# A change to a kernel

A Trainium2 kernel in raw Bass. Each change is traced through the code before it is run; then its result is given, and at the end why.

## The inputs

The reference program's inputs, by name, type and shape:

~~~text
x: float32 [12500, 64]
src: int32 [400000]
dst: int32 [400000]
edge_attr_64: float32 [400000, 64]
edge_type_8: int32 [400000]
node_type_4: int32 [12500]
L0_gnn_W1: float32 [128, 64]
L0_gnn_b1: float32 [64]
L0_gnn_W2: float32 [64, 64]
L0_gnn_b2: float32 [64]
L1_gnn_u: float32 [128, 64]
L1_gnn_W1: float32 [192, 64]
L1_gnn_b1: float32 [64]
L1_gnn_W2: float32 [64, 64]
L1_gnn_b2: float32 [64]
L2_gnn_W_gc: float32 [64, 3]
L2_gnn_b_gc: float32 [1, 3]
L2_gnn_W_lin: float32 [64, 64]
L2_gnn_b_lin: float32 [64]
L3_gnn_Wk: float32 [4, 64, 64]
L3_gnn_Wq: float32 [4, 64, 64]
L3_gnn_Wv: float32 [4, 64, 64]
L3_gnn_Wa: float32 [4, 64, 64]
L3_gnn_rel_att: float32 [4, 8, 16, 16]
L3_gnn_rel_msg: float32 [4, 8, 16, 16]
L3_gnn_rel_pri: float32 [4, 8]
~~~

## The kernel

This version passes the check below. Parts that the changes do not touch are left out, as marked.

~~~python
from contextlib import ExitStack
import concourse.bass as bass
from concourse import mybir
P = 128
SUB = 5
KS = 5
COLS = SUB * KS
F = 64
NB = 7
H, HD, ET, NTY = 4, 16, 8, 4
HR = HD + 1
ROW3 = H * (HR + 1)
AGW = F + 1
LN_EPS = 1e-5
FAR = 1.0e30
SKIP = 1.0e6
F32 = mybir.dt.float32
BF16 = mybir.dt.bfloat16
I32 = mybir.dt.int32
U8 = mybir.dt.uint8
ALU = mybir.AluOpType
ACT = mybir.ActivationFunctionType
AX = mybir.AxisListType.X
def spread(ap, n):
    return ap.unsqueeze(len(ap.shape)).broadcast_to([*ap.shape, n])
def spread_mid(ap, n):
    return ap.unsqueeze(1).broadcast_to([ap.shape[0], n, ap.shape[1]])
def rows(table, index):
    return bass.IndirectOffsetOnAxis(ap=index, axis=0)
class Link:
    def __init__(self, eng, sem, base):
        self.eng, self.sem, self.base, self.n = eng, sem, base, 0
    def __call__(self, ins):
        ins.then_inc(self.sem, 1)
        self.n += 1
        self.eng.wait_ge(self.sem, self.base + self.n)
def gnn_program(nc, x, src, dst, attr, etype, ntype, w, out):
    N, E = x.shape[0], src.shape[0]
    J = E // P
    CL = J // SUB
    T = J // COLS
    NG = T * KS
    NC = P * SUB
    NT = -(-N // P)
    NP = NT * P
    NBAT = NT // NB
    LAST = N - (NT - 1) * P
    assert E == P * SUB * CL and T * KS == CL and T % 2 == 1 and NT % NB == 0 and NBAT % 2 == 0 and NBAT >= 4
    AGR = NP + P
    def scratch(name, shape, dt=F32):
        return nc.dram_tensor(name, shape, dt, kind="Internal").ap()
# ... lines 52 to 64 left out
    def chains(d):
        return d.rearrange("(p s i) f -> p s (i f)", p=P, s=SUB)
    def node_tiles(d):
        return d.rearrange("(t p) f -> p t f", p=P)
    with ExitStack() as ctx, ExitStack() as ctx_a, ExitStack() as ctx_e, ExitStack() as ctx_l:
        def sb(name, shape, dt=F32, stack=ctx):
            return stack.enter_context(nc.sbuf_tensor(name, shape, dt))
        def sem(name):
            return ctx.enter_context(nc.semaphore(name))
        pair = [ctx.enter_context(nc.psum_tensor(f"pair{i}", [P, 1024], F32)) for i in range(2)]
        bank = [ctx.enter_context(nc.psum_tensor(f"bank{i}", [P, 512], F32)) for i in range(4)]
# ... lines 76 to 125 left out
        A = ctx_a
# ... lines 127 to 140 left out
        L = ctx_l
# ... lines 142 to 147 left out
        before = [sb(f"before{i}", [P, SUB, P], BF16, A) for i in range(2)]
# ... lines 149 to 175 left out
        EDG = ctx_e
# ... lines 177 to 218 left out
        d_t1, d_q, d_pr, d_ar, d_mp, d_m, d_dm, d_ex, d_wm, d_ta, d_acc, d_st = [
            sem("d_" + n) for n in ("keep", "side", "prod", "score", "open", "max", "diff", "exp", "wmsg",
                                    "decay", "acc", "staged")]
        g_in = {c: [sem(f"{c}_gat{i}") for i in range(KS)] for c in "bcd"}
        e_in = {c: [sem(f"{c}_side_in{i}") for i in range(2)] for c in "bd"}
        r_out = {c: [sem(f"{c}_run_out{i}") for i in range(2)] for c in "bcd"}
# ... lines 225 to 238 left out
        def run_view(tp, width):
            return run_sb[tp][:, :, 0:KS * width].rearrange("p s (k f) -> p s k f", f=width)
        ZR = 9
        AFL = AGR // P * AGW
        AGG_Z = 16 * SUB * -(-AFL // (COLS * F))
        def sides(t, tp):
            return t * 8 + (16 if tp == 0 else 8)
        def loop(eng, *bounds):
            return nc.Fori(*bounds, engines=(eng.engine,), hint_back_edge=True)
        def each_iteration(eng, body):
            body(0, 0, True)
            with loop(eng, 1, T - 1, 2) as t:
                body(t, 1, False)
                body(t + 1, 0, False)
        wide = lambda v: v.rearrange("(a n) -> a n", a=1).partition_broadcast(P).rearrange("p a n -> p (a n)")
        col = lambda v: v.rearrange("(n a) -> n a", a=1)
        W1, W2 = w["L0_gnn_W1"], w["L0_gnn_W2"]
        loads = [
            (w_ab[:, 0, :], W1[0:F, :]), (w_ab[:, 1, :], W1[F:2 * F, :]),
            (w2_0[0:F, 0, :], W2), (w2_0[F:P, 1, :], W2),
            (b1_0[:], wide(w["L0_gnn_b1"])), (b2_0[:], wide(w["L0_gnn_b2"])),
            (w1_1[:], w["L1_gnn_W1"][0:2 * F, :]), (w1u_1[:], w["L1_gnn_W1"][2 * F:3 * F, :]),
            (u_col[:], col(w["L1_gnn_u"][0])), (b1_1[:], col(w["L1_gnn_b1"])),
            (w2_1[:], w["L1_gnn_W2"]), (b2_1[:], wide(w["L1_gnn_b2"])),
            (w_2[:, 0:F], w["L2_W_lin_T"]), (w_2[:, F:F + 3], w["L2_gnn_W_gc"]),
            (bgc[:], wide(w["L2_gnn_b_gc"][0])), (blin[:], wide(w["L2_gnn_b_lin"])),
        ]
        for ty in range(NTY):
            for i, n in enumerate(("k", "v", "q")):
                loads.append((w_kvq[ty % 2 * F:ty % 2 * F + F, ty // 2, i * F:(i + 1) * F], w[f"L3_gnn_W{n}"][ty]))
            loads.append((w_a3[:, ty, :], w["L3_gnn_Wa"][ty]))
        for h in range(H):
            hs = slice(h * HD, (h + 1) * HD)
            loads.append((rat[hs, :, hs], w["L3_rel_att_T"][h]))
            loads.append((w_rel[F + h * HD:F + (h + 1) * HD, :, F + h * HD:F + (h + 1) * HD],
                          w["L3_gnn_rel_msg"][h].rearrange("e d o -> d e o")))
        loads.append((pri[:], w["L3_gnn_rel_pri"].rearrange("(a h) e -> a h e", a=1).partition_broadcast(F)
                      .rearrange("p a h e -> p (a h) e")))
        W_IN = 16 * len(loads)
        block = ctx.enter_context(nc.Block())
        @block.sync
        def _(sp):
            ids = lambda v: v.rearrange("(p s i) -> p s i", p=P, s=SUB)
            sp.dma_start(dst_i[:], ids(dst)).then_inc(ids_in, 16)
            sp.wait_ge(zeroed, ZR)
            sp.dma_start(src_i[:, :, 0:CL], ids(src)).then_inc(ids_in, 16)
            sp.dma_start(t_idx[:, :, 0:CL], ids(etype)).then_inc(ids_in, 16)
            sp.dma_start(x_sb[:, 0:NT - 1, :], node_tiles(x[0:N - LAST, :])).then_inc(x_in, 16)
            sp.dma_start(x_sb[0:LAST, NT - 1, :], x[N - LAST:N, :]).then_inc(x_in, 16)
            with nc.allow_non_contiguous_dma("small index rows"):
                sp.dma_start(nt_i[:, 0:NT - 1], ntype[0:N - LAST].rearrange("(t p) -> p t", p=P)).then_inc(x_in, 16)
                sp.dma_start(nt_i[0:LAST, NT - 1:NT], ntype[N - LAST:N].rearrange("(p a) -> p a", a=1)).then_inc(x_in, 16)
                dv = dst.rearrange("(q i) -> q i", i=CL)
                sp.dma_start(joins_i[0:1, 0, :], dv[:, 0:1].rearrange("q a -> a q")).then_inc(oob_in, 16)
                sp.dma_start(joins_i[0:1, 1, :], dv[:, CL - 1:CL].rearrange("q a -> a q")).then_inc(oob_in, 16)
            with nc.allow_non_contiguous_dma("weights"):
                for d, s in loads:
                    sp.dma_start(d, s).then_inc(w_in, 16)
            for r in range(SUB):
                flat = agg_d[r].rearrange("(p a) f -> p (a f)", p=P)
                for o in range(0, flat.shape[1], COLS * F):
                    n = min(COLS * F, flat.shape[1] - o)
                    sp.dma_start(flat[:, o:o + n], zeros[:, 0:n]).then_inc(agg_z, 16)
            with loop(sp, 0, NBAT - 1, 2) as b:
                for i in range(2):
                    sp.wait_ge(l_b, b + (i + 1))
                    sp.dma_start(node_tiles(tab_b)[:, bass.ds((b + i) * NB, NB), :], bst[i][:]).then_inc(l_out[i], 16)
            sp.wait_ge(l_a, NBAT + 1)
            sp.dma_start(node_tiles(tab_a), side[:]).then_inc(l_ao, 16)
            def load_attr(t, tp, first):
                if not first:
                    sp.wait_ge(a_red, t * KS - KS + 1)
                sp.dma_start(at[tp][:].rearrange("p s k f -> p s (k f)"),
                             chains(attr)[:, :, bass.ds(t * (KS * F), KS * F)]).then_inc(a_ld[tp], 16)
            each_iteration(sp, load_attr)
            def first_out(n):
                sp.wait_ge(fr, 16 * SUB * (n + 1))
                sp.dma_start(chains(starts_d)[:, :, 0:F], first_rows[:]).then_inc(fr_w, 16)
                sp.wait_ge(fr_w, 16 * (n + 1))
            sp.wait_ge(scat, 16 * NT)
            first_out(0)
            def edge_io(c, side_done, run_done, run_d, width, with_side):
                def load(t, tp):
                    sp.dma_start(edge0[tp][:].rearrange("p s k f -> p s (k f)"),
                                 chains(starts_d)[:, :, bass.ds(t * (KS * F), KS * F)]).then_inc(e_in[c][tp], 16)
                def store(t, tp):
                    sp.dma_start(chains(run_d)[:, :, bass.ds(t * (KS * width), KS * width)],
                                 run_view(tp, width).rearrange("p s k f -> p s (k f)")).then_inc(r_out[c][tp], 16)
                def body(t, tp):
                    if with_side:
                        sp.wait_ge(side_done, t * KS)
                        load(t + 1, 1 - tp)
                    sp.wait_ge(run_done, t * KS)
                    store(t - 1, 1 - tp)
                if with_side:
                    load(0, 0)
                    load(1, 1)
                with loop(sp, 1, T - 3, 2) as t:
                    body(t, 1)
                    body(t + 1, 0)
                body(T - 2, 1)
                sp.wait_ge(run_done, (T - 1) * KS)
                store(T - 2, 1)
                sp.wait_ge(run_done, T * KS)
                store(T - 1, 0)
                for tp in range(2):
                    sp.wait_ge(r_out[c][tp], 16 + 16 * ((T + 1 - tp) // 2))
            def carry_out(n, car, width):
                sp.wait_ge(k_row, n + 1)
                sp.dma_start(car[0:NC, :].rearrange("(c p) f -> p c f", p=P), full[:, :, 0:width]).then_inc(k_out, 16)
                sp.dma_start(car[NC:NC + 1, :], neutral[0:1, 0:width]).then_inc(k_out, 16)
            edge_io("b", b_a, b_s, run0, F, True)
            carry_out(0, car0, F)
            def agg_in(b, bp):
                for r in range(SUB):
                    sp.dma_start(ac[bp][:, r, :, :], node_tiles(agg_d[r][0:NP, :])[:, bass.ds(b * NB, NB), :]
                                 ).then_inc(n_ac[bp], 16)
            def table_out(c, b, table):
                sp.wait_ge(n_use[c], b + 1)
                sp.dma_start(node_tiles(table)[:, bass.ds(b * NB, NB), :], x_sb[:, bass.ds(b * NB, NB), :]
                             ).then_inc(n_out[c], 16)
            for r in range(SUB):
                sp.wait_ge(a_sc[r], 16 * NG)
            agg_in(0, 0)
            agg_in(1, 1)
            with loop(sp, 0, NBAT - 3, 2) as b:
                for i in range(2):
                    table_out("1", b + i, tab_x2)
                    agg_in(b + i + 2, i)
            for b in range(NBAT - 2, NBAT):
                table_out("1", b, tab_x2)
            edge_io("c", None, c_s, run2, F, False)
            carry_out(1, car2, F)
            t_rows = tab_t.rearrange("(t p e) f -> p t (e f)", p=P, e=ET)
            with loop(sp, 0, NT - 1, 2) as n:
                for i in range(2):
                    sp.wait_ge(ta3, n * 2 + (2 * i + 4))
                    sp.dma_start(t_rows[:, bass.ds(n + i, 1), :], trow[i][:].rearrange("p e f -> p (e f)").unsqueeze(1)
                                 ).then_inc(t_o[i], 16)
            sp.wait_ge(tq, NT)
            sp.dma_start(node_tiles(tab_q), side[:]).then_inc(n_out["2"], 16)
            sp.wait_ge(scat, 2 * 16 * NT)
            first_out(1)
            edge_io("d", d_q, d_acc, run3, ROW3, True)
            carry_out(2, car3, ROW3)
            sp.wait_ge(n_use["3"], NBAT)
            sp.dma_start(node_tiles(out[0:N - LAST, :]), x_sb[:, 0:NT - 1, :]).then_inc(o_out, 16)
            sp.dma_start(out[N - LAST:N, :], x_sb[0:LAST, NT - 1, :]).then_inc(o_out, 16)
            sp.wait_ge(o_out, 32)
        @block.gpsimd
        def _(pool):
            pool.memset(ident[:], 0.0).then_inc(cst_p, 1)
            pool.memset(upper[:], 1.0).then_inc(cst_p, 1)
            pool.iota(iota_i[:], [[1, P]], base=0, channel_multiplier=0).then_inc(cst_p, 1)
            pool.iota(spare_i[:], [[0, 1]], base=NP, channel_multiplier=1).then_inc(cst_p, 1)
            pool.wait_ge(cst_p, 4)
            pool.affine_select(out=ident[:], in_=ident[:], compare_op=ALU.not_equal, fill=1.0, base=0,
                               pattern=[[-1, P]], channel_multiplier=1).then_inc(cst_p, 1)
            pool.affine_select(out=upper[:], in_=upper[:], compare_op=ALU.is_ge, fill=0.0, base=-1,
                               pattern=[[1, P]], channel_multiplier=-1).then_inc(cst_p, 1)
            pool.wait_ge(agg_z, AGG_Z)
            def scatter_add(t, tp, first):
                for k in range(KS):
                    n = t * KS + k
                    pool.wait_ge(a_row, n + 1)
                    pool.nop(nofuse=True)
                    pool.wait_ge(a_idx, n + 1)
                    pool.nop(nofuse=True)
                    for r in range(SUB):
                        if not (first and k == 0):
                            pool.wait_ge(a_sc[r], n * 16)
                            pool.nop(nofuse=True)
                        pool.indirect_dma_start(
                            agg_d[r], rows(agg_d[r], ag_idx[:, k, r:r + 1]), sums[:, k, r, :], None,
                            bounds_check=AGR - 1, oob_is_err=True, compute_op=ALU.add).then_inc(a_sc[r], 16)
            each_iteration(pool, scatter_add)
            def to_starts(n, table, table_ready, ready):
                pool.wait_ge(table_ready, ready)
                pool.wait_ge(a_done, 1)
                pool.wait_ge(e0_z, 16 * T)
                if n:
                    pool.wait_ge(fr_w, 16)
                    for tp in range(2):
                        pool.wait_ge(e_in["b"][tp], 16 * ((T + 1 - tp) // 2))
                for i in range(SUB):
                    pool.indirect_dma_start(first_rows[:, i, :], None, table, rows(table, first_i[:, i:i + 1])
                                            ).then_inc(fr, 16)
                for t in range(NT):
                    pool.indirect_dma_start(starts_d, rows(starts_d, start_x[:, t:t + 1]), side[:, t, :], None,
                                            bounds_check=E - 1, oob_is_err=False).then_inc(scat, 16)
            to_starts(0, tab_a, l_ao, 16)
            for i in range(2):
                pool.wait_ge(l_out[i], 16 + 8 * NBAT)
            def gathers(c, table, width, staged, per, used):
                def body(t, tp, first):
                    pool.wait_ge(staged, (t + 1) * per)
                    pool.nop(nofuse=True)
                    for k in range(KS):
                        if not first:
                            pool.wait_ge(used, t * KS + (k - KS + 1))
                            pool.nop(nofuse=True)
                        for s in range(SUB):
                            pool.indirect_dma_start(gat[:, k, s, 0:width], None, table,
                                                    rows(table, gi[tp][:, s, k:k + 1])).then_inc(g_in[c][k], 16)
                each_iteration(pool, body)
            def node_rows(c, run_d, car, width, n):
                def batch(b, bp):
                    pool.wait_ge(n_st[c], b * 2 + 2)
                    pool.nop(nofuse=True)
                    for i in range(NB):
                        pool.indirect_dma_start(r1[bp][:, i, 0:width], None, run_d,
                                                rows(run_d, est[bp][:, i:i + 1])).then_inc(n_r[c][bp], 16)
                        pool.indirect_dma_start(r2[bp][:, i, 0:width], None, car,
                                                rows(car, cst[bp][:, i:i + 1])).then_inc(n_r[c][bp], 16)
                tag = {"1": "b", "2": "c", "3": "d"}[c]
                for tp in range(2):
                    pool.wait_ge(r_out[tag][tp], 16 + 16 * ((T + 1 - tp) // 2))
                pool.wait_ge(k_out, 32 * (n + 1))
                batch(0, 0)
                batch(1, 1)
                with loop(pool, 2, NBAT - 1, 2) as b:
                    for i in range(2):
                        pool.wait_ge(n_use[c], b + (i - 1))
                        pool.nop(nofuse=True)
                        batch(b + i, i)
            gathers("b", tab_b, F, b_st, 3, b_u)
            node_rows("1", run0, car0, F, 0)
            pool.wait_ge(n_out["1"], 16 * NBAT)
            gathers("c", tab_x2, F, c_st, 2, c_s)
            node_rows("2", run2, car2, F, 1)
            to_starts(1, tab_q, n_out["2"], 16)
            for i in range(2):
                pool.wait_ge(t_o[i], 16 + 8 * NT)
            gathers("d", tab_t, 2 * F, d_st, 3, d_wm)
            node_rows("3", run3, car3, ROW3, 2)
        @block.scalar
        def _(act):
            act.wait_ge(zeroed, ZR)
            act.wait_ge(x_in, 64)
            def stage_x(b):
                act.activation(xst[:], x_sb[:, bass.ds(b * NB, NB), :], ACT.Copy).then_inc(l_st, 1)
            stage_x(0)
            with loop(act, 0, NBAT - 1, 2) as b0:
                for i in range(2):
                    b = b0 + i
                    act.wait_ge(l_tr, b + 1)
                    stage_x(b + 1)
                    act.activation(xTs[i][:, 0:4, :], pair[0][0:F, 0:512].rearrange("p (c n) -> p c n", c=4),
                                   ACT.Copy).then_inc(l_ev, 1)
                    act.activation(xTs[i][:, 4:NB, :], pair[0][0:F, 512:512 + (NB - 4) * P]
                                   .rearrange("p (c n) -> p c n", n=P), ACT.Copy).then_inc(l_ev, 1)
                    act.wait_ge(l_mm, b + 1)
                    act.wait_ge(l_out[i], b * 8 + (16 if i == 0 else 8))
                    act.activation(bst[i][:], pair[1][:, 0:NB * P].rearrange("p (c n) -> p c n", n=P)[:, :, F:2 * F],
                                   ACT.Copy).then_inc(l_b, 1)
            def stage_a(t, tp):
                cs = bass.ds(t * KS, KS)
                act.activation(st_hi[tp][:], s_hi[:, :, cs], ACT.Copy, scale=float(P)).then_inc(a_st, 1)
                act.activation(st_lo[tp][:], s_lo[:, :, cs], ACT.Copy).then_inc(a_st, 1)
                act.activation(st_dh[tp][:], d_hi[:, :, cs], ACT.Copy).then_inc(a_st, 1)
                act.activation(st_dl[tp][:], d_lo[:, :, cs], ACT.Copy).then_inc(a_st, 1)
                act.activation(st_s[tp][:], src_i[:, :, cs], ACT.Copy).then_inc(a_st, 1)
                act.activation(st_d[tp][:], src_i[:, :, cs], ACT.Identity, bias=spare[:, 0:1], scale=-1.0
                               ).then_inc(a_st, 1)
            act.wait_ge(prep, 1)
            stage_a(0, 0)
            def phase_a(t, tp, first):
                act.dma_start(starts_d.rearrange("(p j) f -> p (j f)", p=P)[:, bass.ds(t * (COLS * F), COLS * F)],
                              zeros[:]).then_inc(e0_z, 16)
                for k in range(KS):
                    n = t * KS + k
                    act.wait_ge(a_eq, n + 1)
                    if not (first and k < 2):
                        act.wait_ge(a_red, n - 1)
                    act.activation(same_bf[(tp + k) % 2][:], same[(tp + k) % 2][:], ACT.Copy).then_inc(a_sb, 1)
                    act.wait_ge(a_red, n + 1)
                    if not first:
                        for r in range(SUB):
                            act.wait_ge(a_sc[r], n * 16 - 16 * (KS - 1))
                    act.activation(sums[:, k, :, :],
                                   bank[(tp + k) % 2][:, 0:SUB * AGW].rearrange("p (c f) -> p c f", c=SUB),
                                   ACT.Copy).then_inc(a_row, 1)
                    if k == 2:
                        if not first:
                            act.wait_ge(a_idx, t * KS)
                        stage_a(t + 1, 1 - tp)
            each_iteration(act, phase_a)
            def stage(c, st, index, t, tp, with_pen):
                cs = bass.ds(t * KS, KS)
                act.activation(gi[tp][:], index[:, :, cs], ACT.Copy).then_inc(st, 1)
                act.activation(ct[tp][:], cont[:, :, cs], ACT.Copy).then_inc(st, 1)
                if with_pen:
                    act.activation(pn[tp][:], cont[:, :, cs], ACT.Copy, bias=-FAR, scale=FAR).then_inc(st, 1)
            act.wait_ge(a_done, 1)
            stage("b", b_st, src_i, 0, 0, True)
            def phase_b(t, tp, first):
                for k in range(KS):
                    n = t * KS + k
                    act.wait_ge(b_tr, n + 1)
                    if not (first and k < 2):
                        act.wait_ge(b_msg, n - 1)
                    q = (tp + k) % 2
                    act.activation(hT[q][:, 0:2, :], bank[q][:, 0:256].rearrange("p (c n) -> p c n", c=2),
                                   ACT.Relu).then_inc(b_h, 1)
                    act.activation(hT[q][0:F, 2, :], bank[q][0:F, 256:384], ACT.Relu).then_inc(b_h, 1)
                    if k == 2:
                        if not first:
                            act.wait_ge(b_s, t * KS)
                        stage("b", b_st, src_i, t + 1, 1 - tp, True)
            each_iteration(act, phase_b)
            def stage_nodes(c, b, bp):
                act.activation(est[bp][:], end_x[:, bass.ds(b * NB, NB)], ACT.Copy).then_inc(n_st[c], 1)
                act.activation(cst[bp][:], car_x[:, bass.ds(b * NB, NB)], ACT.Copy).then_inc(n_st[c], 1)
            def root(c, b, i):
                act.wait_ge(n_s[c], b)
                act.activation(sm[:, 2, :], sm[:, 1, :], ACT.Sqrt, bias=eps_c[:, 0:1], scale=1.0 / F
                               ).then_inc(n_a2[c], 1)
            def node_loop(c, body):
                stage_nodes(c, 0, 0)
                stage_nodes(c, 1, 1)
                with loop(act, 0, NBAT - 1, 2) as b:
                    for i in range(2):
                        body(b + i)
                        act.wait_ge(n_r[c][i], b * (16 * NB) + 32 * NB)
                        stage_nodes(c, b + (i + 2), i)
            def stage1(b):
                root("1", b * 2 + 1, 0)
                act.wait_ge(n_m["1"], b * 3 + 1)
                act.activation(cT[:, 0:4, :], pair[0][:, 0:512].rearrange("p (c n) -> p c n", c=4),
                               ACT.Copy).then_inc(n_a2["1"], 1)
                act.activation(cT[:, 4:NB, :], pair[0][:, 512:NB * P].rearrange("p (c n) -> p c n", n=P),
                               ACT.Copy).then_inc(n_a2["1"], 1)
                act.wait_ge(n_m["1"], b * 3 + 2)
                act.activation(hTn[:, 0:4, :], pair[1][0:F, 0:512].rearrange("p (c n) -> p c n", c=4),
                               ACT.Relu, bias=c_1[:, 0:1]).then_inc(n_a2["1"], 1)
                act.activation(hTn[:, 4:NB, :], pair[1][0:F, 512:NB * P].rearrange("p (c n) -> p c n", n=P),
                               ACT.Relu, bias=c_1[:, 0:1]).then_inc(n_a2["1"], 1)
                root("1", b * 2 + 2, 1)
            node_loop("1", stage1)
            act.wait_ge(n_use["1"], NBAT)
            stage("c", c_st, src_i, 0, 0, False)
            def phase_c(t, tp, first):
                if not first:
                    act.wait_ge(c_s, t * KS)
                stage("c", c_st, src_i, t + 1, 1 - tp, False)
            each_iteration(act, phase_c)
            def stage2(b):
                act.wait_ge(n_m["2"], b * 2 + 1)
                act.activation(cT[0:F, 0:4, :], pair[0][0:F, 0:512].rearrange("p (c n) -> p c n", c=4),
                               ACT.Copy).then_inc(n_a2["2"], 1)
                act.activation(cT[0:F, 4:NB, :], pair[0][0:F, 512:NB * P].rearrange("p (c n) -> p c n", n=P),
                               ACT.Copy).then_inc(n_a2["2"], 1)
                root("2", b + 1, 0)
            node_loop("2", stage2)
            def evac_xm(n, i):
                act.wait_ge(tp1, n + 1)
                act.activation(xmT[i][:], bank[i][:, 0:2 * P].rearrange("p (a n) -> p a n", a=2), ACT.Copy
                               ).then_inc(ta1, 1)
            def evac_kv(n, i):
                act.wait_ge(tp2, n + 1)
                act.activation(kvT[i][:], pair[0][:, 0:P], ACT.Copy).then_inc(ta2, 1)
            evac_xm(0, 0)
            evac_kv(0, 0)
            with loop(act, 0, NT - 1, 2) as n:
                for i in range(2):
                    evac_xm(n + (i + 1), 1 - i)
                    evac_kv(n + (i + 1), 1 - i)
                    act.wait_ge(tp4, n + (i + 1))
                    act.wait_ge(t_o[i], n * 8 + 16)
                    for hb in range(2):
                        act.activation(trow[i][:, 4 * hb:4 * hb + 4, :],
                                       pair[1][:, 512 * hb:512 * hb + 512].rearrange("p (e f) -> p e f", e=4),
                                       ACT.Copy).then_inc(ta3, 1)
            stage("d", d_st, t_idx, 0, 0, True)
            def phase_d(t, tp, first):
                for k in range(KS):
                    n = t * KS + k
                    q = (tp + k) % 2
                    act.wait_ge(d_dm, n * 2 + 2)
                    if not (first and k < 2):
                        act.wait_ge(d_acc, n - 1)
                    act.activation(al[q][:], dm[q][:, 0, :, :], ACT.Exp).then_inc(d_ex, 1)
                    act.activation(wm[q][:, :, :, HD], dm[q][:, 1, :, :], ACT.Exp).then_inc(d_ex, 1)
                    if k == 2:
                        if not first:
                            act.wait_ge(d_acc, t * KS)
                        stage("d", d_st, t_idx, t + 1, 1 - tp, True)
            each_iteration(act, phase_d)
            act.wait_ge(k_sc, 1)
            act.activation(fullT[0:H * HR, 2:4, :], fullT[0:H * HR, 2:4, :], ACT.Exp).then_inc(k_ev, 1)
            def stage3(b):
                act.wait_ge(n_v["3"], b * 2 + 1)
                act.activation(s4[:, 3:5, :, :], s4[:, 1:3, :, :], ACT.Exp).then_inc(n_a2["3"], 1)
                act.wait_ge(n_m["3"], b * 2 + 1)
                act.activation(cT[0:F, 0:4, :], pair[0][0:F, 0:512].rearrange("p (c n) -> p c n", c=4),
                               ACT.Copy).then_inc(n_a2["3"], 1)
                act.activation(cT[0:F, 4:NB, :], pair[0][0:F, 512:NB * P].rearrange("p (c n) -> p c n", n=P),
                               ACT.Copy).then_inc(n_a2["3"], 1)
                root("3", b + 1, 0)
            node_loop("3", stage3)
        @block.tensor
        def _(pe):
            def transposes(dst_pair, source, m):
                pe.nop(nofuse=True)
                for i in range(NB):
                    last = pe.transpose(dst_pair[0:m, i * P:(i + 1) * P], source[:, i, 0:m], ident[:])
                return last
# ... lines 646 to 658 left out
            def x_products(b, i):
                pe.wait_ge(l_ev, b * 2 + 2)
                pe.wait_ge(l_a, b + 1)
                for c in range(NB):
                    last = pe.matmul(pair[1][:, c * P:(c + 1) * P], xTs[i][:, c, :],
                                     w_ab[:].rearrange("p a f -> p (a f)"), start=True, stop=True)
                last.then_inc(l_mm, 1)
# ... lines 666 to 673 left out
            def rank_rows(t, tp, k, first):
                q = (tp + k) % 2
                n = t * KS + k
                if not (first and k < 2):
                    pe.wait_ge(a_eq, n - 1)
                for s in range(SUB):
                    o = pair[q][:, s * P:(s + 1) * P]
                    pe.matmul(o, spread(st_hi[tp][:, s, k], P), idn_bf[:],
                              start=True, stop=False)
                    last = pe.matmul(o, spread(st_lo[tp][:, s, k], P), idn_bf[:],
                                     start=False, stop=True)
                last.then_inc(a_bc, 1)
            def reduce_cols(t, tp, k, early, first_ever):
# ... lines 687 to 692 left out
                pe.wait_ge(a_sb, n + 1)
                if not early:
                    pe.wait_ge(a_row, n - 1)
                if not first_ever:
                    pe.wait_ge(a_tt, n)
                for s in range(SUB):
# ... lines 699 to 706 left out
            def phase_a(t, tp, first):
                pe.wait_ge(a_st, t * 6 + 6)
                for k in range(KS):
                    rank_rows(t, tp, k, first)
                    if k:
                        reduce_cols(t, tp, k - 1, first and k - 1 < 2, first and k == 1)
                reduce_cols(t, tp, KS - 1, False, False)
            each_iteration(pe, phase_a)
# ... lines 715 to 721 left out
            def rows_T(t, tp, k, early):
                q = (tp + k) % 2
                n = t * KS + k
                pe.wait_ge(b_u, n + 1)
                if not early:
                    pe.wait_ge(b_h, n * 2 - 2)
                pe.nop(nofuse=True)
                for i in range(2):
                    pe.transpose(bank[q][:, i * P:(i + 1) * P],
                                 ub[q][:, 2 * i:2 * i + 2, :].rearrange("p s f -> p (s f)"), ident[:])
                pe.transpose(bank[q][0:F, 2 * P:3 * P], ub[q][:, 4, :], ident[:]).then_inc(b_tr, 1)
            def messages(t, tp, k, early):
                q = (tp + k) % 2
                n = t * KS + k
                pe.wait_ge(b_h, n * 2 + 2)
                if not early:
                    pe.wait_ge(b_s, n - 1)
                o = bank[2 + q]
                for i in range(2):
                    pe.matmul(o[:, i * P:(i + 1) * P], hT[q][:, i, :], w2_0[:].rearrange("p a f -> p (a f)"),
                              start=True, stop=True)
                pe.matmul(o[:, 2 * P:2 * P + F], hT[q][0:F, 2, :], w2_0[0:F, 0, :], start=True, stop=True
                          ).then_inc(b_msg, 1)
            def phase_b(t, tp, first):
                for k in range(KS):
                    rows_T(t, tp, k, first and k < 2)
                    if k:
                        messages(t, tp, k - 1, first and k - 1 < 2)
                    elif not first:
                        messages(t - 1, 1 - tp, KS - 1, False)
            each_iteration(pe, phase_b)
            messages(T - 1, 0, KS - 1, False)
            def carry(n, width, parts):
                pe.wait_ge(k_tl, n + 1)
                for j in range(parts):
                    for s in range(SUB):
                        last = pe.transpose(pair[j][0:width, s * P:(s + 1) * P], tails[:, s, j, 0:width], ident[:])
                last.then_inc(k_tr, 1)
                pe.wait_ge(k_fu, n + 1)
                for j in range(parts):
                    for c in range(SUB):
                        last = pe.transpose(bank[j][:, c * width:(c + 1) * width],
                                            fullT[0:width, j, c * P:(c + 1) * P], ident[0:width, 0:width])
                last.then_inc(k_tb, 1)
# ... lines 766 to 787 left out
            def xm_T(n, i):
                pe.wait_ge(tv, n + 1)
                pe.nop(nofuse=True)
                for a in range(2):
                    last = pe.transpose(bank[i][:, a * P:(a + 1) * P],
                                        xm[i][:, 2 * a:2 * a + 2, :].rearrange("p a f -> p (a f)"), ident[:])
                last.then_inc(tp1, 1)
            def project(n, i):
                pe.wait_ge(ta1, n + 1)
                for a in range(2):
                    pe.matmul(pair[0][:, 0:P], w_kvq[:, a, 0:2 * F], xmT[i][:, a, :], start=(a == 0), stop=(a == 1))
                for a in range(2):
                    last = pe.matmul(pair[0][:, 512:512 + F], xmT[i][:, a, :], w_kvq[:, a, 2 * F:3 * F],
                                     start=(a == 0), stop=(a == 1))
                last.then_inc(tp2, 1)
# ... lines 803 to 827 left out
        def _(v):
            TT = v.tensor_tensor
            TS = v.tensor_scalar
            tokens = iter(range(20))
            def token():
                i = next(tokens)
                return v.memset(marks[:, i:i + 1], 0.0)
# ... lines 835 to 901 left out
            def compare(t, tp, k, first):
                q = (tp + k) % 2
                n = t * KS + k
                early = first and k < 2
                v.wait_ge(a_bc, n + 1)
                if not early:
                    v.wait_ge(a_red, n - 1)
                TT(same[q][:], pair[q][:, 0:SUB * P].rearrange("p (s n) -> p s n", s=SUB),
# ... lines 910 to 916 left out
            def table_rows(t, tp, k, first):
                n = t * KS + k
                q = (tp + k) % 2
                v.wait_ge(a_red, n + 1)
                if not (first and k == 0):
                    v.wait_ge(a_idx, n)
                v.scalar_tensor_tensor(ag_t[:], bank[3][:, 0:SUB], 1.0, st_d[tp][:, :, k], ALU.min,
                                       ALU.mult).then_inc(a_tt, 1)
                if not first:
                    for r in range(SUB):
                        v.wait_ge(a_sc[r], n * 16 - 16 * (KS - 1))
                v.wait_ge(a_tt, n + 1)
                TT(ag_idx[:, k, :], ag_t[:], st_s[tp][:, :, k], ALU.add).then_inc(a_idx, 1)
            def phase_a(t, tp, first):
                v.wait_ge(a_st, t * 6 + 6)
                for k in range(KS):
                    compare(t, tp, k, first)
                    if k:
                        table_rows(t, tp, k - 1, first)
                table_rows(t, tp, KS - 1, first)
# ... lines 937 to 940 left out
            W = lambda i: nwork[:, i, :]
# ... lines 942 to 969 left out
            def previous(tp, k, width, first):
                if k:
                    return run_view(tp, width)[:, :, k - 1, :]
                return zst[:, :, 0:width] if first else run_view(1 - tp, width)[:, :, KS - 1, :]
            def open_max(t, tp, k, first):
                TT(p1[:], previous(tp, k, F, first), spread(pn[tp][:, :, k], F), ALU.add).then_inc(b_p1, 1)
            def run_max(t, tp, k):
                n = t * KS + k
                if k == 0:
                    v.wait_ge(r_out["b"][tp], sides(t, tp))
                v.wait_ge(b_msg, n + 1)
                v.wait_ge(b_p1, n + 1)
                TT(run_view(tp, F)[:, :, k, :], p1[:],
                   bank[2 + (tp + k) % 2][:, 0:SUB * F].rearrange("p (s f) -> p s f", s=SUB), ALU.max
                   ).then_inc(b_s, 1)
            def phase_b(t, tp, first):
                v.wait_ge(b_st, t * 3 + 3)
                v.wait_ge(e_in["b"][tp], sides(t, tp))
                for k in range(KS):
                    n = t * KS + k
                    back = (t, tp, k - 2) if k >= 2 else None if first else (t - 1, 1 - tp, k + KS - 2)
                    was_first = first and k == 2
                    if not (first and k == 0):
                        v.wait_ge(b_a, n)
                    TT(t1[:], cur[:], spread(ct[tp][:, :, k], F), ALU.mult).then_inc(b_t1, 1)
                    if back:
                        if not was_first:
                            v.wait_ge(b_s, n - 2)
                        open_max(*back, was_first)
                    v.wait_ge(b_t1, n + 1)
                    if not (first and k == 0):
                        v.wait_ge(b_u, n)
                    TT(cur[:], t1[:], edge0[tp][:, :, k, :], ALU.add).then_inc(b_a, 1)
                    if back:
                        run_max(*back)
                    v.wait_ge(g_in["b"][k], t * (16 * SUB) + 16 * SUB)
                    v.wait_ge(b_a, n + 1)
                    if not (first and k < 2):
                        v.wait_ge(b_tr, n - 1)
                    TT(ub[(tp + k) % 2][:], cur[:], gat[:, k, :, 0:F], ALU.add).then_inc(b_u, 1)
# ... lines 1010 to 1015 left out
            def carry(n, width, parts, run_done):
# ... lines 1017 to 1031 left out
                if n == 0:
                    v.tensor_tensor_scan(fT(0), JP, tT(0), -FAR, ALU.add, ALU.max).then_inc(k_fu, 1)
                elif n == 1:
                    v.tensor_tensor_scan(fT(0), J0, tT(0), 0.0, ALU.mult, ALU.add).then_inc(k_fu, 1)
                else:
# ... lines 1037 to 1058 left out
            def norm(c, link, y, roots, dst):
                link(v.tensor_reduce(sm[:, 0, :], y, AX, ALU.add))
                link(TS(sm[:, 0, :], sm[:, 0, :], -1.0 / F, None, ALU.mult))
                link(TT(y, y, spread(sm[:, 0, :], F), ALU.add))
                link(TT(sq[:], y, y, ALU.mult))
                v.tensor_reduce(sm[:, 1, :], sq[:], AX, ALU.add).then_inc(n_s[c], 1)
                v.wait_ge(n_a2[c], roots)
                link(v.reciprocal(sm[:, 3, :], sm[:, 2, :]))
                return TT(dst, y, spread(sm[:, 3, :], F), ALU.mult)
            def batches(c, per, body):
                with loop(v, 0, NBAT - 1, 2) as b:
                    for i in range(2):
                        link = Link(v, ch_n[c], (b + i) * per)
                        v.wait_ge(n_r[c][i], b * (16 * NB) + 32 * NB)
                        body(b + i, i, link)
                        assert link.n == per, (c, link.n)
            def cols(a, b):
                return a[:, bass.ds(b * NB, NB)]
# ... lines 1077 to 1098 left out
            def phase_c(t, tp, first):
                v.wait_ge(c_st, t * 2 + 2)
                v.wait_ge(r_out["c"][tp], sides(t, tp))
                for k in range(KS):
                    n = t * KS + k
                    if not (first and k == 0):
                        v.wait_ge(c_s, n)
                    TT(p1[:], previous(tp, k, F, first), spread(ct[tp][:, :, k], F), ALU.mult).then_inc(c_t1, 1)
                    v.wait_ge(c_t1, n + 1)
                    v.wait_ge(g_in["c"][k], t * (16 * SUB) + 16 * SUB)
                    TT(run_view(tp, F)[:, :, k, :], p1[:], gat[:, k, :, 0:F], ALU.add).then_inc(c_s, 1)
            each_iteration(v, phase_c)
# ... lines 1111 to 1130 left out
            def mask_x3(n, i):
                TT(xm[i][:], spread_mid(x_sb[:, bass.ds(n, 1), :].rearrange("p a f -> p (a f)"), NTY),
                   spread(nmask[:, :, bass.ds(n, 1)].rearrange("p y a -> p (y a)"), F), ALU.mult).then_inc(tv, 1)
# ... lines 1134 to 1141 left out
            def rows3(tp):
                return run_sb[tp][:].rearrange("p s (k h d) -> p s k h d", k=KS, h=H)
            zrow = zst[:].rearrange("p s (h d) -> p s h d", h=H)
            def before3(tp, k, first):
                if k:
                    return rows3(tp)[:, :, k - 1]
                return zrow if first else rows3(1 - tp)[:, :, KS - 1]
            def weigh(t, tp, k):
                n, q = t * KS + k, (tp + k) % 2
                v.wait_ge(d_ex, n * 2 + 2)
                TT(wm[q][:, :, :, 0:HD], gat[:, k, :, F:2 * F].rearrange("p s (h d) -> p s h d", h=H),
                   spread(wm[q][:, :, :, HD], HD), ALU.mult).then_inc(d_wm, 1)
            def decay(t, tp, k, first):
                n, q = t * KS + k, (tp + k) % 2
                if not (first and k == 0):
                    v.wait_ge(d_acc, n)
                TT(ta[:], before3(tp, k, first)[:, :, :, 0:HR], spread(al[q][:], HR), ALU.mult).then_inc(d_ta, 1)
            def accumulate(t, tp, k):
                n, q = t * KS + k, (tp + k) % 2
                v.wait_ge(d_ta, n + 1)
                v.wait_ge(d_wm, n + 1)
                TT(rows3(tp)[:, :, k, :, 0:HR], ta[:], wm[q][:], ALU.add).then_inc(d_acc, 1)
            def phase_d(t, tp, first):
# ... lines 1165 to 1167 left out
                for k in range(KS):
                    n, q = t * KS + k, (tp + k) % 2
                    back = (t, tp, k - 1) if k else None if first else (t - 1, 1 - tp, KS - 1)
                    if not (first and k == 0):
                        v.wait_ge(d_q, n)
                    TT(t1[:], cur[:], spread(ct[tp][:, :, k], F), ALU.mult).then_inc(d_t1, 1)
                    if back:
                        weigh(*back)
                    v.wait_ge(d_t1, n + 1)
                    if not (first and k == 0):
                        v.wait_ge(d_pr, n)
                        v.wait_ge(d_ar, n)
                    TT(cur[:], t1[:], edge0[tp][:, :, k, :], ALU.add).then_inc(d_q, 1)
                    if back:
                        decay(*back, first and k == 1)
                    v.wait_ge(d_q, n + 1)
                    v.wait_ge(g_in["d"][k], t * (16 * SUB) + 16 * SUB)
                    TT(pr[:], gat[:, k, :, 0:F], cur[:], ALU.mult).then_inc(d_pr, 1)
                    if back:
                        accumulate(*back)
                    v.wait_ge(d_pr, n + 1)
                    if not (first and k == 0):
                        v.wait_ge(d_dm, n * 2)
                    v.tensor_reduce(ar[:], pr[:].rearrange("p s (h d) -> p s h d", h=H), AX, ALU.add
# ... lines 1192 to 1198 left out
                    v.wait_ge(d_m, n + 1)
                    if not (first and k < 2):
                        v.wait_ge(d_ex, n * 2 - 2)
                    TT(dm[q][:, 0], mp[:], mx, ALU.subtract).then_inc(d_dm, 1)
# ... lines 1203 to 1238 left out
_INS = ["x", "src", "dst", "edge_attr_64", "edge_type_8", "node_type_4"]
_WEIGHTS = ["L0_gnn_W1", "L0_gnn_b1", "L0_gnn_W2", "L0_gnn_b2", "L1_gnn_u", "L1_gnn_W1", "L1_gnn_b1",
            "L1_gnn_W2", "L1_gnn_b2", "L2_gnn_W_gc", "L2_gnn_b_gc", "L2_gnn_b_lin", "L3_gnn_Wk", "L3_gnn_Wq",
            "L3_gnn_Wv", "L3_gnn_Wa", "L3_gnn_rel_msg", "L3_gnn_rel_pri"]
def kernel(**inputs):
# ... lines 1244 to 1252 left out
    for name, a in laid.items():
        arrays[f"in_{name}"] = a
        aps[name] = nc.dram_tensor(f"in_{name}", a.shape, _mybir.dt.from_np(a.dtype), kind="ExternalInput").ap()
    shape = laid["x"].shape
    out = nc.dram_tensor("out_0", shape, _mybir.dt.float32, kind="ExternalOutput").ap()
# ... lines 1258 to 1261 left out
~~~

## The check

Each version is built for the chip and then run in the instruction-level simulator with its race detector on. The run must end, and the outputs must be finite and agree with the reference within bounds. A version can fail by a data race, a semaphore race, a deadlock, NaN or inf, wrong values, a read of memory that it has not written, or a refusal by the build. The simulator fills memory that was never written with NaN and refuses most reads of bytes that still belong to an earlier tile.

## Change 1, to the kernel above

~~~diff
--- before.py
+++ after.py
@@ -438,6 +438,12 @@
                             pool.wait_ge(used, t * KS + (k - KS + 1))
                             pool.nop(nofuse=True)
                         for s in range(SUB):
+                            if k:
+                                pool.wait_ge(g_in[c][k - 1], t * (16 * SUB) + 16 * (s + 1))
+                                pool.nop(nofuse=True)
+                            elif not first:
+                                pool.wait_ge(g_in[c][KS - 1], t * (16 * SUB) - 16 * (SUB - 1 - s))
+                                pool.nop(nofuse=True)
                             pool.indirect_dma_start(gat[:, k, s, 0:width], None, table,
                                                     rows(table, gi[tp][:, s, k:k + 1])).then_inc(g_in[c][k], 16)
                 each_iteration(pool, body)
~~~

### Trace

1. The diff has one hunk, in `gathers` on the Pool queue. Before each `pool.indirect_dma_start(gat[:, k, s, 0:width], ...)` it adds a wait and a nop. For `k` above 0 the wait is on `g_in[c][k - 1]` at `t * 80 + 16 * (s + 1)`. For `k == 0` outside the first trip it is on `g_in[c][KS - 1]` at `t * 80 - 16 * (4 - s)`. It touches no buffer, bank, shape or index. It serves passes b, c and d.

2. Increments: each gather does `.then_inc(g_in[c][k], 16)`, and five gathers (s = 0..4) share one semaphore per trip. `g_in[c][k]` therefore reaches 80 after trip 0, 160 after trip 1 and 80T at the end. The Vector readers wait `t * (16 * SUB) + 16 * SUB`, the full count of the trip.

3. Could the values be unreachable? In trip 0, k=1 waits on `g_in[c][0]` at 16, 32, 48, 64 and 80, and all five gathers of k=0 were issued before. At t=1, k=0 waits on `g_in[c][4]` at 16..80, which trip 0 supplies. At t=2 it is 96..160, supplied by trips 0 and 1. At t=T-1 the top value is 80(T-1), supplied by trip T-2. At k=4 the value reads `g_in[c][3]` of the same trip, already issued. Every producer precedes its wait in Pool order and needs nothing later from Pool, so no cycle arises.

4. Could a slot be overwritten early or an index be stale? The old waits `staged` and `used` remain, and added waits only delay issue. `gi[tp]` is still restaged only after the Vector step that waited for the gathers reading it. In pass b, `stage` for t+1 runs after `b_s >= t * KS`. Data ordering is unchanged, and `gat` slots are still held by `used`.

5. Are the operands legal? `t` is a Python 0 in the first body and a loop value afterwards. `t * 80 - 64` at t=1 is 16, never negative. The form resembles `n * 16 - 16 * (KS - 1)`, used for `a_sc`. Each wait is followed by a nop, so it stands apart from the previous wait and the DMA.

6. Which increment meets the new wait? Take the first body, k=1, s=0: `g_in[c][0] >= 16`. At k=0 in that body neither added branch runs, and the `used` wait is skipped too, so five gathers go out back to back after `staged`. All five are in flight on one semaphore. The Trainium skill's DMA page says that two DMAs on the same queue are not ordered in completion, and that two in flight sharing a semaphore can fill each other's count. Value 16 may come from gather s=0, from another one, or from a mixture of engine increments. The same holds for 32, 48 and 64; only 80 (s=4) is definite.

7. Does some ordering in steady state repair this? Gather (1,1) waits for `g_in[c][0] >= 32`, which says nothing about the completion of gather (1,0). So the five increments of `g_in[c][1]` are mutually unordered as well. At k=2, s=0, value 16 on `g_in[c][1]` is again open, possibly with some of those gathers complete and others in flight. At t=1, k=0, s=0, `used >= 1` covers step 0 only, so the five gathers of step 4 may still be in flight while the wait asks for 16.

8. Can increments of different trips mix? For `g_in[c][0]` at t=1, new gathers go out after `used >= 1`, and that step waited for the full 80. The base of each trip is thus settled, and the ambiguity lies only within a group of five.

9. Do the printed waits elsewhere rely on partial counts of concurrent DMAs? `fr` is waited at `16 * SUB * (n + 1)`, `scat` at `16 * NT * (n+1)`, and `n_r` at whole batches. `a_sc[r]` steps by 16, but every scatter on r first waits for its predecessor's count, so those increments are ordered one by one. The added waits have no such chain.

10. Weighing: no deadlock, no data hazard and no illegal operand appear. The data result does not depend on which gather met the threshold, so values would stay right. The fault is a wait at 16, 32, 48 or 64 that different unordered DMA increments can meet. It is met first in pass b, first body, k=1, s=0, on every schedule. The race detector is expected to report it as a semaphore race. The remaining doubt is whether it orders gathers of one Pool queue among themselves.

Verdict before the run: it fails with a semaphore race (chance of passing: 20 in 100).

### Result

The version failed with a semaphore race.

~~~text
SemaphoreRace: Pool (I-1290) waits for semaphore $170 b_gat0 >= 16, which can be met by Pool (I-1276) (incremented it to 16) and also by Pool (I-1288) (incremented it to 80): on hardware the wait may pass after either.
~~~

## Trying a fix

Step 6 already found it: `b_gat0 >= 16` is the first body's wait at k=1, s=0, and I-1276 and I-1288 raise that semaphore to 16 and 80. Only the full count of a step is definite, so one such wait must precede each next step's gathers.

~~~diff
--- before.py
+++ after.py
@@ -438,11 +438,11 @@
                             pool.wait_ge(used, t * KS + (k - KS + 1))
                             pool.nop(nofuse=True)
+                        if k:
+                            pool.wait_ge(g_in[c][k - 1], t * (16 * SUB) + 16 * SUB)
+                            pool.nop(nofuse=True)
+                        elif not first:
+                            pool.wait_ge(g_in[c][KS - 1], t * (16 * SUB))
+                            pool.nop(nofuse=True)
                         for s in range(SUB):
-                            if k:
-                                pool.wait_ge(g_in[c][k - 1], t * (16 * SUB) + 16 * (s + 1))
-                                pool.nop(nofuse=True)
-                            elif not first:
-                                pool.wait_ge(g_in[c][KS - 1], t * (16 * SUB) - 16 * (SUB - 1 - s))
-                                pool.nop(nofuse=True)
                             pool.indirect_dma_start(gat[:, k, s, 0:width], None, table,
                                                     rows(table, gi[tp][:, s, k:k + 1])).then_inc(g_in[c][k], 16)
~~~

Each new wait now asks for `t * 80 + 80`, or `t * 80` at k=0, which needs all five gathers of the previous step. Later increments of that semaphore are issued after the wait on Pool, so they cannot race it. At most five gathers of a pass stay in flight, as the change intended. All counted gathers were issued earlier, so no cycle arises. A small risk is a second fault in passes c or d that this one hid. Chance of passing: 94 in 100.

The patched version passed the check.

The pass confirms that full-count waits end the race and that passes c and d hid no second fault; the patched version was not run on a chip. The patch cures the fault and keeps the limit of five gathers in flight. It gives up the rolling overlap: the next step's first gather now waits for all five of the step before, not for a count of 16.

## Why change 1 failed

The Trainium skill's DMA page has the rule: DMAs in flight on one semaphore can fill each other's count. Before the change the printed waits on `g_in` asked for full counts.

On a chip the early wait would only loosen the throttle on gathers in flight (not run). It guards no data: readers of `gat` wait for the full 80 per trip, and slot reuse is held by `used`. The checker alone objects.

The trace in hindsight. The forecast before the first run was right, and its cause is the reported one. Step 6 decided it. Step 9 rightly separated this from `a_sc`, where each scatter after the first on r waits for its predecessor, and from `fr`, `scat` and `n_r`, which are waited at whole groups. The doubt left in step 10, whether the detector orders gathers of one Pool queue among themselves, is settled: it does not order their completion increments. The patched version agrees with step 6, that 80 is the definite count, and with step 3, that the producers precede their waits. No step rested on left-out lines.

To carry over. When a change adds a wait on a semaphore that several DMAs increment, check that its threshold needs every increment that is ordered neither after the wait nor after the increments it counts. A partial count of DMAs in flight together names no particular DMA, even where all were issued from one queue.
